# Pacing of the per-edge attention-score gathers on the GpSimd queue in the attention stage

A Trainium2 kernel in raw Bass, reviewed for correctness before it was run.

## The reference

~~~python
import numpy as np
import jax
import jax.numpy as jnp
def _softmax(x, axis=-1):
    return jax.nn.softmax(x, axis=axis)
def _gelu(x):
    return jax.nn.gelu(x, approximate=True)
def _silu(x):
    return jax.nn.silu(x)
def _sigmoid(x):
    return jax.nn.sigmoid(x)
def _layernorm(x, axis=-1, eps=1e-05):
    m = jnp.mean(x, axis=axis, keepdims=True)
    v = jnp.var(x, axis=axis, keepdims=True)
    return (x - m) / jnp.sqrt(v + eps)
def _scatter_add(tgt, idx, src, axis=0):
    return tgt.at[idx].add(src)
def _segment_sum(src, seg, n):
    return jax.ops.segment_sum(src, seg, n)
kernel_name = 'mk_gnn_ffn_d2_gnn_r8_13be2c'
def setup_inputs(seed: int=0):
    np.random.seed(seed)
    _w = jnp.asarray
    def _rec_inputs():
        import jax
        import jax.numpy as jnp
        _gk = jax.random.key(seed)
        x = -0.0003019 + 1 * jax.random.normal(jax.random.fold_in(_gk, 1), (2500, 1024), jnp.float32)
        src = jax.random.randint(jax.random.fold_in(_gk, 2), (40000,), 0, 2500, jnp.int32)
        dst = jnp.minimum((2500 * jax.random.uniform(jax.random.fold_in(_gk, 3), (40000,)) ** 2.0).astype(jnp.int32), 19999)
        _o = jnp.argsort(dst, stable=True)
        src = src[_o]
        dst = dst[_o]
        edge_weight = jax.random.uniform(jax.random.fold_in(_gk, 12), (40000,), jnp.float32, 0.0, 0.999998)
        return (x, src, dst, edge_weight)
    x, src, dst, edge_weight = _rec_inputs()
    def _L0_gnn_setup():
        import jax, jax.numpy as jnp
        import numpy as np
        N_NODES = 2500
        N_EDGES = 40000
        F_IN = 1024
        F_OUT = 1024
        key = jax.random.key(seed)
        k1, k2, k3, k4, k5 = jax.random.split(key, 5)
        x = jax.random.normal(k1, (N_NODES, F_IN), dtype=jnp.float32)
        std = 1.0 / np.sqrt(F_OUT)
        W = jax.random.uniform(k2, (F_IN, F_OUT), minval=-std, maxval=std, dtype=jnp.float32)
        edge_w = jax.random.uniform(k3, (N_EDGES,), dtype=jnp.float32)
        src = jax.random.randint(k4, (N_EDGES,), 0, N_NODES, dtype=jnp.int32)
        dst = jax.random.randint(k5, (N_EDGES,), 0, N_NODES, dtype=jnp.int32)
        return {'x': x, 'W': W, 'edge_w': edge_w, 'src': src, 'dst': dst}
    _L0_gnn_all = _L0_gnn_setup()
    _L0_gnn_in = {k: v for k, v in _L0_gnn_all.items() if k in ('W',)}
    del _L0_gnn_all
    def _L0_ffn_setup():
        import jax, jax.numpy as jnp
        import numpy as np
        LN_EPS = 1e-05
        def layer_norm(x, g, b):
            mu = jnp.mean(x, axis=-1, keepdims=True)
            var = jnp.mean(jnp.square(x - mu), axis=-1, keepdims=True)
            return (x - mu) * jax.lax.rsqrt(var + LN_EPS) * g + b
        def ternary_quant(w):
            scale = 1.0 / jnp.clip(jnp.mean(jnp.abs(w)), 1e-05)
            wq = jnp.clip(jnp.round(w * scale), -1.0, 1.0) / scale
            return w + jax.lax.stop_gradient(wq - w)
        key = jax.random.key(seed)
        ks = jax.random.split(key, 3)
        dim, hidden = (1024, 512)
        B, S = (8, 1024)
        x = jax.random.normal(ks[0], (B, S, dim), dtype=jnp.float32)
        w1 = jax.random.normal(ks[1], (hidden, dim), dtype=jnp.float32) * 0.02
        w2 = jax.random.normal(ks[2], (dim, hidden), dtype=jnp.float32) * 0.02
        return {'x': x, 'ln1_g': jnp.ones((dim,), jnp.float32), 'ln1_b': jnp.zeros((dim,), jnp.float32), 'w1': w1, 'b1': jnp.zeros((hidden,), jnp.float32), 'ln2_g': jnp.ones((hidden,), jnp.float32), 'ln2_b': jnp.zeros((hidden,), jnp.float32), 'w2': w2, 'b2': jnp.zeros((dim,), jnp.float32)}
    _L0_ffn_all = _L0_ffn_setup()
    _L0_ffn_in = {k: v for k, v in _L0_ffn_all.items() if k in ('ln1_g', 'ln1_b', 'w1', 'b1', 'ln2_g', 'ln2_b', 'w2', 'b2')}
    del _L0_ffn_all
    def _L1_gnn_setup():
        import jax, jax.numpy as jnp
        import numpy as np
        N, IN_FEAT, OUT_FEAT, HEADS, E = (2500, 1024, 256, 4, 40000)
        NEG_SLOPE = 0.2
        key = jax.random.key(seed)
        k1, k2, k3, k4, k5, k6 = jax.random.split(key, 6)
        h = jax.random.normal(k1, (N, IN_FEAT), dtype=jnp.float32)
        src = jax.random.randint(k2, (E,), 0, N, dtype=jnp.int32)
        dst = jax.random.randint(k3, (E,), 0, N, dtype=jnp.int32)
        W = jax.random.normal(k4, (HEADS, IN_FEAT, OUT_FEAT), dtype=jnp.float32) * (1.0 / np.sqrt(IN_FEAT))
        a_l = jax.random.normal(k5, (HEADS, OUT_FEAT), dtype=jnp.float32) * (1.0 / np.sqrt(OUT_FEAT))
        a_r = jax.random.normal(k6, (HEADS, OUT_FEAT), dtype=jnp.float32) * (1.0 / np.sqrt(OUT_FEAT))
        return {'h': h, 'W': W, 'a_l': a_l, 'a_r': a_r, 'src': src, 'dst': dst}
    _L1_gnn_all = _L1_gnn_setup()
    _L1_gnn_in = {k: v for k, v in _L1_gnn_all.items() if k in ('W', 'a_l', 'a_r')}
    del _L1_gnn_all
    def _L1_ffn_setup():
        import jax, jax.numpy as jnp
        import numpy as np
        D = 1024
        H = 256
        E = 8
        TOP_K = 2
        N_SHARED = 1
        B, S = (2, 1024)
        key = jax.random.key(seed)
        ks = jax.random.split(key, 12)
        sc = 0.02
        return {'hidden': jax.random.normal(ks[0], (B, S, D), jnp.float32), 'router_w': jax.random.normal(ks[1], (D, E), jnp.float32) * sc, 'router_b': jnp.zeros((E,), jnp.float32), 'sw1': jax.random.normal(ks[2], (D, H), jnp.float32) * sc, 'sb1': jnp.zeros((H,), jnp.float32), 'sw2': jax.random.normal(ks[3], (H, D), jnp.float32) * sc, 'sb2': jnp.zeros((D,), jnp.float32), 'rw1': jax.random.normal(ks[4], (E, D, H), jnp.float32) * sc, 'rb1': jnp.zeros((E, H), jnp.float32), 'rw2': jax.random.normal(ks[5], (E, H, D), jnp.float32) * sc, 'rb2': jnp.zeros((E, D), jnp.float32)}
    _L1_ffn_all = _L1_ffn_setup()
    _L1_ffn_in = {k: v for k, v in _L1_ffn_all.items() if k in ('router_w', 'router_b', 'sw1', 'sb1', 'sw2', 'sb2', 'rw1', 'rb1', 'rw2', 'rb2')}
    del _L1_ffn_all
    return {'x': x, 'src': src, 'dst': dst, 'edge_weight': edge_weight, 'L0_gnn_W': _L0_gnn_in['W'], 'L0_ffn_ln1_g': _L0_ffn_in['ln1_g'], 'L0_ffn_ln1_b': _L0_ffn_in['ln1_b'], 'L0_ffn_w1': _L0_ffn_in['w1'], 'L0_ffn_b1': _L0_ffn_in['b1'], 'L0_ffn_ln2_g': _L0_ffn_in['ln2_g'], 'L0_ffn_ln2_b': _L0_ffn_in['ln2_b'], 'L0_ffn_w2': _L0_ffn_in['w2'], 'L0_ffn_b2': _L0_ffn_in['b2'], 'L1_gnn_W': _L1_gnn_in['W'], 'L1_gnn_a_l': _L1_gnn_in['a_l'], 'L1_gnn_a_r': _L1_gnn_in['a_r'], 'L1_ffn_router_w': _L1_ffn_in['router_w'], 'L1_ffn_router_b': _L1_ffn_in['router_b'], 'L1_ffn_sw1': _L1_ffn_in['sw1'], 'L1_ffn_sb1': _L1_ffn_in['sb1'], 'L1_ffn_sw2': _L1_ffn_in['sw2'], 'L1_ffn_sb2': _L1_ffn_in['sb2'], 'L1_ffn_rw1': _L1_ffn_in['rw1'], 'L1_ffn_rb1': _L1_ffn_in['rb1'], 'L1_ffn_rw2': _L1_ffn_in['rw2'], 'L1_ffn_rb2': _L1_ffn_in['rb2']}
def reference(x, src, dst, edge_weight, L0_gnn_W, L0_ffn_ln1_g, L0_ffn_ln1_b, L0_ffn_w1, L0_ffn_b1, L0_ffn_ln2_g, L0_ffn_ln2_b, L0_ffn_w2, L0_ffn_b2, L1_gnn_W, L1_gnn_a_l, L1_gnn_a_r, L1_ffn_router_w, L1_ffn_router_b, L1_ffn_sw1, L1_ffn_sb1, L1_ffn_sw2, L1_ffn_sb2, L1_ffn_rw1, L1_ffn_rb1, L1_ffn_rw2, L1_ffn_rb2):
    import jax
    import jax.numpy as jnp
    def _L0_gnn_ref(x, W, edge_w, src, dst):
        import jax, jax.numpy as jnp
        import numpy as np
        N_NODES = 2500
        N_EDGES = 40000
        F_IN = 1024
        F_OUT = 1024
        support = jnp.matmul(x, W)
        messages = support[src] * edge_w[:, None]
        out = jax.ops.segment_sum(messages, dst, num_segments=N_NODES)
        return out
    def _L0_ffn_ref(x, ln1_g, ln1_b, w1, b1, ln2_g, ln2_b, w2, b2):
        import jax, jax.numpy as jnp
        import numpy as np
        LN_EPS = 1e-05
        def layer_norm(x, g, b):
            mu = jnp.mean(x, axis=-1, keepdims=True)
            var = jnp.mean(jnp.square(x - mu), axis=-1, keepdims=True)
            return (x - mu) * jax.lax.rsqrt(var + LN_EPS) * g + b
        def ternary_quant(w):
            scale = 1.0 / jnp.clip(jnp.mean(jnp.abs(w)), 1e-05)
            wq = jnp.clip(jnp.round(w * scale), -1.0, 1.0) / scale
            return w + jax.lax.stop_gradient(wq - w)
        h = layer_norm(x, ln1_g, ln1_b)
        h = jnp.einsum('bsd,hd->bsh', h, ternary_quant(w1)) + b1
        h = jax.nn.gelu(h, approximate=False)
        h = layer_norm(h, ln2_g, ln2_b)
        out = jnp.einsum('bsh,dh->bsd', h, ternary_quant(w2)) + b2
        return out
    def _L1_gnn_ref(h, W, a_l, a_r, src, dst):
        import jax, jax.numpy as jnp
        import numpy as np
        N, IN_FEAT, OUT_FEAT, HEADS, E = (2500, 1024, 256, 4, 40000)
        NEG_SLOPE = 0.2
        z = jnp.einsum('ni,hif->nhf', h, W)
        el = jnp.einsum('nhf,hf->nh', z, a_l)
        er = jnp.einsum('nhf,hf->nh', z, a_r)
        e = jax.nn.leaky_relu(el[src] + er[dst], NEG_SLOPE)
        m = jax.ops.segment_max(e, dst, num_segments=N)
        ex = jnp.exp(e - m[dst])
        s = jax.ops.segment_sum(ex, dst, num_segments=N)
        alpha = ex / s[dst]
        out = jax.ops.segment_sum(alpha[:, :, None] * z[src], dst, num_segments=N)
        return out.reshape(N, HEADS * OUT_FEAT)
    def _L1_ffn_ref(hidden, router_w, router_b, sw1, sb1, sw2, sb2, rw1, rb1, rw2, rb2):
        import jax, jax.numpy as jnp
        import numpy as np
        D = 1024
        H = 256
        E = 8
        TOP_K = 2
        N_SHARED = 1
        B, S = (2, 1024)
        b, s, d = hidden.shape
        T = b * s
        flat = hidden.reshape(T, d)
        router_logits = flat @ router_w + router_b
        router_probs = jax.nn.softmax(router_logits, axis=-1)
        topk_probs, topk_idx = jax.lax.top_k(router_probs, TOP_K)
        weights = jnp.zeros_like(router_probs).at[jnp.arange(T)[:, None], topk_idx].add(topk_probs)
        sh = jax.nn.gelu(flat @ sw1 + sb1, approximate=False)
        shared_out = (sh @ sw2 + sb2) / N_SHARED
        h1 = jax.nn.gelu(jnp.einsum('td,edh->teh', flat, rw1) + rb1[None], approximate=False)
        expert_out = jnp.einsum('teh,ehd->ted', h1, rw2) + rb2[None]
        mixed = jnp.einsum('ted,te->td', expert_out, weights)
        return (shared_out + mixed).reshape(b, s, d)
    x = x + _L0_gnn_ref(_layernorm(x, axis=-1), L0_gnn_W, edge_weight, src, dst)
    x = x + _L0_ffn_ref(_layernorm(x, axis=-1)[None], L0_ffn_ln1_g, L0_ffn_ln1_b, L0_ffn_w1, L0_ffn_b1, L0_ffn_ln2_g, L0_ffn_ln2_b, L0_ffn_w2, L0_ffn_b2)[0]
    x = x + _L1_gnn_ref(_layernorm(x, axis=-1), L1_gnn_W, L1_gnn_a_l, L1_gnn_a_r, src, dst)
    x = x + _L1_ffn_ref(_layernorm(x, axis=-1)[None], L1_ffn_router_w, L1_ffn_router_b, L1_ffn_sw1, L1_ffn_sb1, L1_ffn_sw2, L1_ffn_sb2, L1_ffn_rw1, L1_ffn_rb1, L1_ffn_rw2, L1_ffn_rb2)[0]
    return x
_drawn_inputs = setup_inputs
def setup_inputs(seed=0):
    import zlib
    import numpy as np
    out = dict(_drawn_inputs(seed))
    spreads = {'L0_ffn_ln1_g': (1.0, 0.2),
     'L0_ffn_ln1_b': (0.0, 0.476),
     'L0_ffn_b1': (0.0, 0.1),
     'L0_ffn_ln2_g': (1.0, 0.2),
     'L0_ffn_ln2_b': (0.0, 0.383),
     'L0_ffn_b2': (0.0, 0.1),
     'L1_ffn_router_b': (0.0, 0.8),
     'L1_ffn_sb1': (0.0, 0.729),
     'L1_ffn_sb2': (0.0, 0.1),
     'L1_ffn_rb1': (0.0, 0.8),
     'L1_ffn_rb2': (0.0, 0.422)}
    factors = {}
    for name, (base, spread) in spreads.items():
        noise = np.random.default_rng([zlib.crc32(name.encode()), seed]).standard_normal(out[name].shape)
        drawn = base * np.exp(spread * noise) if base else spread * noise
        out[name] = jnp.asarray(drawn.astype(out[name].dtype))
    for name, factor in factors.items():
        out[name] = (out[name] * factor).astype(out[name].dtype)
    return out
~~~

## The kernel before

This version passed the check below.

Parts that the change does not touch are left out, as marked.

~~~python
from contextlib import ExitStack
import concourse.bass as bass
from concourse import mybir
F32 = mybir.dt.float32
F32R = mybir.dt.float32r
BF16 = mybir.dt.bfloat16
I32 = mybir.dt.int32
U32 = mybir.dt.uint32
ALU = mybir.AluOpType
ACT = mybir.ActivationFunctionType
AX = mybir.AxisListType
P = 128
N_NODES = 2500
N_EDGES = 40000
D = 1024
KD = D // P
HALF = 512
EPS = 1e-5
NT = -(-N_NODES // P)
LAST = N_NODES - (NT - 1) * P
NPAD = NT * P
EP, EC = 125, 320
GT = 2
NG = (N_EDGES + NT * (GT * P - 1)) // (GT * P)
NE = NG * GT
LISTS = 4
HID = 512
KH = HID // P
HEADS = 4
HF = D // HEADS
SLOPE = 0.2
BIG = 1e30
FAR = 1e6
NATIVE = 3
AHEAD = 4
EXPERTS = 8
EH = 256
TOPK = 2
NPAIR = NT * TOPK
PG = (N_NODES * TOPK + EXPERTS * (GT * P - 1)) // (GT * P)
PG += PG % 2
PT = PG * GT
BATCH = 16
BATCHES = (BATCH,) * (NE // BATCH - 1) + (BATCH // 2, BATCH // 2)
NB = len(BATCHES)
BATCH_AT = tuple(sum(BATCHES[:b]) for b in range(NB))
BATCH_OF = tuple(b for b in range(NB) for _ in range(BATCHES[b]))
SPLIT_BEFORE = {max(0, at - 7): b for b, at in enumerate(BATCH_AT)}
TURN_BEFORE = {max(0, at - 5): b for b, at in enumerate(BATCH_AT)}
COPY_BEFORE = {max(0, at - 4): b for b, at in enumerate(BATCH_AT)}
PRODUCTS = 6 * KD
Z_FIRST = 80
FIRST_NORM = ((0, 3, 0), (3, 7, 2), (7, 13, 6), (13, 20, 12))
FIRST_STATS = {0: (3, 4), 1: (5, 6), 2: (7, 8), 3: (9, 10), 4: (11,), 5: (12,), 6: (13, 14), 7: (15,), 8: (16,),
               9: (17,), 10: (18,), 11: (19,)}
SECOND_NORM = ((0, 10, 16), (10, 20, 26))
PLACED = 124
SCATTERED = EC - PLACED
RING = 6
RANK_STEPS = ((0, 4), (4, 11), (11, NT))
FIRST_PLACED = 3
SORT_STEPS = NT + 3
LAST_PLACED = 26
# ... lines 64 to 109 left out
class Alloc:
# ... lines 111 to 117 left out
    def sb(self, name, shape, dt=F32):
        return self.ctx.enter_context(self.nc.sbuf_tensor(name, shape, dt))
    def psum(self, name, shape, dt=F32):
        return self.ctx.enter_context(self.nc.psum_tensor(name, shape, dt))
    def sem(self, name):
        self.sems.append(self.nc.alloc_semaphore(name))
# ... lines 124 to 130 left out
def stage_sort_and_project(nc, g):
    with ExitStack() as ctx:
# ... lines 133 to 192 left out
        SUMS, QUANTS, SCORES = 0, 8, 16
# ... lines 194 to 662 left out
def stage_first_ffn(nc, g):
    with ExitStack() as ctx:
# ... lines 665 to 691 left out
        STEPS = 2 * NT + 6
# ... lines 693 to 803 left out
            for s in range(STEPS):
                if s <= 3:
                    high(s)
                for k, (first, end, at) in enumerate(FIRST_NORM):
                    if at == s:
                        act.wait_ge(mv_ready, end)
                        s_.activation(std[:, first:end], mv[:, first:end, 1], ACT.Sqrt, bias=eps_eps[:, 0:1],
                                      scale=1.0 + EPS).then_inc(std_ready, 1)
                for k, (first, end, at) in enumerate(SECOND_NORM):
                    if at == s:
                        act.wait_ge(mv2_ready, end)
                        s_.activation(std2[:, first:end], mv2[:, first:end, 1], ACT.Sqrt,
                                      bias=g.eps[:, 0:1]).then_inc(std2_ready, 1)
                n = tile_of(s, 0)
                if n is not None:
                    act.wait_ge(rstd_ready, 1 + max(k for k in range(len(FIRST_NORM)) if FIRST_NORM[k][0] <= n))
                    at_least(act, turned_ready, n - 1)
                    s_.activation(rows[:, n % 2, :], g.x_all[:, n, :], ACT.Identity, bias=nmr[:, n:n + 1],
                                  scale=rstd[:, n:n + 1]).then_inc(rows_ready, 1)
                if s > 3:
                    high(s)
                n = tile_of(s, 4)
                if n is not None:
                    act.wait_ge(pre_ready, n + 1)
                    s_.activation(hidden[:, n, :], hidden[:, n, :], ACT.Gelu).then_inc(hidden_ready, 1)
                n = tile_of(s, 0, 1)
                if n is not None:
                    act.wait_ge(rstd2_ready, 1 if n < SECOND_NORM[0][1] else 2)
                    if n < 2:
                        act.wait_ge(turned_ready, NT)
                    at_least(act, turned2_ready, n - 1)
                    s_.activation(rows2[:, n % 2, :], hidden[:, n, :], ACT.Identity, bias=nmr2[:, n:n + 1],
                                  scale=rstd2[:, n:n + 1]).then_inc(rows2_ready, 1)
                n = tile_of(s, 2, 1)
                if n is not None:
                    act.wait_ge(turned2_ready, n + 1)
                    if n < 2:
                        act.wait_ge(h1_ready, NT - 1 + n)
                    at_least(act, h2_ready, n - 1)
                    s_.copy(hi2[:, n % 2].rearrange("p k n -> p (k n)"), turned[:, n % 2, :]).then_inc(hi2_ready, 1)
        @block.vector
        def _(dve):
            v = nc.vector
            st = Steps(dve, v_done)
            def first_stats(n):
                at_least(dve, mv_ready, n - 1)
                st.done(v.bn_stats(stats[:, n % 2, 0, :], g.x_all[:, n, 0:HALF]))
                st.link(v.bn_stats(stats[:, n % 2, 1, :], g.x_all[:, n, HALF:D]))
                v.bn_aggr(mv[:, n, :], stats[:, n % 2]).then_inc(mv_ready, 1)
            def scales(first, end, mv, std, rstd, nmr, ready):
                st.link(v.reciprocal(rstd[:, first:end], std[:, first:end]))
                v.scalar_tensor_tensor(out=nmr[:, first:end], in0=mv[:, first:end, 0], scalar=-1.0,
                                       in1=rstd[:, first:end], op0=ALU.mult, op1=ALU.mult).then_inc(ready, 1)
            v.memset(eps_eps[:], EPS * EPS)
            for n in range(FIRST_NORM[0][1]):
                first_stats(n)
            def shift_in_parts():
                dve.wait_ge(small_in, 64)
                st.done(v.tensor_copy(shift1_parts[:, 0, :], shift1[:]))
                st.link(v.tensor_copy(shift2_parts[:, 0, :], shift2[:]))
                v.tensor_tensor(shift1_parts[:, 1, :], shift1[:], shift1_parts[:, 0, :].bitcast(F32), ALU.subtract)
                v.tensor_tensor(shift2_parts[:, 1, :], shift2[:], shift2_parts[:, 0, :].bitcast(F32),
                                ALU.subtract).then_inc(shift_ready, 1)
            def low(s):
                n = tile_of(s, 2)
                if n is not None:
                    dve.wait_ge(hi_ready, n + 1)
                    v.tensor_tensor(lo[:, n % 2].rearrange("p k n -> p (k n)"), turned[:].rearrange("p h n -> p (h n)"),
                                    hi[:, n % 2].bitcast(F32).rearrange("p k n -> p (k n)"), ALU.subtract).then_inc(lo_ready, 1)
            for s in range(STEPS):
                if s <= 3:
                    low(s)
                for k, (first, end, at) in enumerate(FIRST_NORM):
                    if at == s:
                        dve.wait_ge(std_ready, k + 1)
                        scales(first, end, mv, std, rstd, nmr, rstd_ready)
                for k, (first, end, at) in enumerate(SECOND_NORM):
                    if at == s:
                        dve.wait_ge(std2_ready, k + 1)
                        scales(first, end, mv2, std2, rstd2, nmr2, rstd2_ready)
                if s == 0:
                    shift_in_parts()
                    dve.wait_ge(bias_summed, 1)
                    v.scalar_tensor_tensor(out=b1[:], in0=h1[:, 0, :], scalar=g.unit[:, 0:1], in1=b1[:], op0=ALU.mult,
                                           op1=ALU.add).then_inc(bias_ready, 1)
                if s == 2:
                    dve.wait_ge(bias_summed, 2)
                    dve.wait_ge(late_in, 32)
                    v.scalar_tensor_tensor(out=b2, in0=h2[:, 0].rearrange("p h n -> p (h n)"), scalar=g.unit[:, 1:2],
                                           in1=b2, op0=ALU.mult, op1=ALU.add).then_inc(bias_ready, 1)
                if s > 3:
                    low(s)
                n = tile_of(s, 3)
                if n is not None:
                    dve.wait_ge(h1_ready, n + 1)
                    if n == 0:
                        dve.wait_ge(bias_ready, 1)
                    v.scalar_tensor_tensor(out=hidden[:, n, :], in0=h1[:, n % 2, :], scalar=g.unit[:, 0:1], in1=b1[:],
                                           op0=ALU.mult, op1=ALU.add).then_inc(pre_ready, 1)
                n = tile_of(s, 5)
                if n is not None:
                    dve.wait_ge(hidden_ready, n + 1)
                    at_least(dve, mv2_ready, n - 1)
                    st.link(v.bn_stats(stats2[:, n % 2, 0, :], hidden[:, n, :]))
                    v.bn_aggr(mv2[:, n, :], stats2[:, n % 2, 0, :]).then_inc(mv2_ready, 1)
                for n in FIRST_STATS.get(s, ()):
                    first_stats(n)
                n = tile_of(s, 2, 1)
                if n is not None:
                    dve.wait_ge(hi2_ready, n + 1)
                    v.tensor_tensor(lo2[:, n % 2].rearrange("p k n -> p (k n)"), turned[:, n % 2, :],
                                    hi2[:, n % 2].bitcast(F32).rearrange("p k n -> p (k n)"), ALU.subtract).then_inc(lo2_ready, 1)
                n = tile_of(s, 4, 1)
                if n is not None:
                    dve.wait_ge(h2_ready, n + 1)
                    dve.wait_ge(shifted, n + 1)
                    v.scalar_tensor_tensor(out=g.x_all[:, n, :], in0=h2[:, n % 2].rearrange("p h n -> p (h n)"),
                                           scalar=g.unit[:, 1:2], in1=g.x_all[:, n, :], op0=ALU.mult,
                                           op1=ALU.add).then_inc(x_ready, 1)
                n = tile_of(s, 5, 1)
                if n is not None:
                    dve.wait_ge(x_ready, n + 1)
                    at_least(dve, x_mv_ready, n - 1)
                    st.done(v.bn_stats(stats3[:, n % 2, 0, :], g.x_all[:, n, 0:HALF]))
                    st.link(v.bn_stats(stats3[:, n % 2, 1, :], g.x_all[:, n, HALF:D]))
                    v.bn_aggr(g.node_mv[:, n, :], stats3[:, n % 2]).then_inc(x_mv_ready, 1)
def attention_turns():
    left = NT * PRODUCTS - Z_FIRST
    spread = NE - BATCHES[-1]
    done = Z_FIRST
    yield None, range(0, Z_FIRST)
    for n in range(NE):
        upto = Z_FIRST + min(left, left * (n + 1) // spread)
        yield n, range(done, upto)
        done = upto
def stage_attention(nc, g):
    with ExitStack() as ctx:
        a = Alloc(nc, ctx)
        sb = lambda n, s, dt=F32: a.sb(f"t_{n}", s, dt)
        sem = lambda n: a.sem(f"t_{n}")
        high_at = nc.sbuf_base
        w_hi = sb("w_hi", [P, KD, D], F32R)
        low_at = nc.sbuf_base
        w_lo = sb("w_lo", [P, KD, D], F32R)
        w_raw = nc.alloc_sbuf_tensor_at("t_w_raw", [P, KD, D], F32, offset=low_at)
        pair_bytes = 2 * 4 * KD * GT * P
        pair_hi = nc.alloc_sbuf_tensor_at("t_pair_hi", [P, 2, KD, GT * P], F32R, offset=high_at)
        pair_lo = nc.alloc_sbuf_tensor_at("t_pair_lo", [P, 2, KD, GT * P], F32R, offset=high_at + pair_bytes)
        zout = sb("zout", [P, 2, D])
        hi, lo = sb("hi", [P, 2, KD, P], F32R), sb("lo", [P, 2, KD, P], F32R)
        std, rstd, nmr = (sb(n, [P, NT]) for n in ("std", "rstd", "nmr"))
        minus_place = sb("minus_place", [P, NE])
        apart = sb("apart", [P, 8, P], F32R)
        never = sb("never", [P, HEADS, P], F32R)
        pick = sb("pick", [P, BATCH], F32R)
        el_parts = sb("el_parts", [P, 2, HEADS, 2, BATCH], F32R)
        el_rows = sb("el_rows", [P, 2, HEADS * P], F32R)
        largest, by_node = sb("largest", [P, 2, HEADS]), sb("by_node", [P, NT, HEADS])
        turned, z = a.psum("t_turned", [P, 2, HALF]), a.psum("t_z", [P, 2, HALF])
        masked, row_bank = a.psum("t_masked", [P, 3, HALF]), a.psum("t_row_bank", [P, HALF])
        PAIRS, SC = NT // GT, 4 * HEADS
        BLOCKS = tuple((n, min(P, NE - n)) for n in range(0, NE, P))
        place_turned = sb("place_turned", [P, len(BLOCKS), P], BF16)
        far = sb("far", [P, BATCH])
        score_rows = zout[0:SC, :, 0:GT * P]
        w_in = [sem(f"w_in{k}") for k in range(KD // 2)]
        xn_even, xn_odd = sem("xn_even"), sem("xn_odd")
        el_in = [sem(f"el_in{b}") for b in range(NB)]
        stored = [sem(f"stored{k}") for k in range(2)]
        (w_high, w_low, std_ready, rstd_ready, turned_back, scores_done, turned_ready, hi_ready, lo_ready, scores_ready,
         scores_kept, el_stored, apart_ready, pick_ready, parts_ready, rows_turned, rows_ready, masked_ready,
         taken, z_ready, z_kept, v_done, places_turned, places_kept, places_stored) = (sem(n) for n in (
             "w_high w_low std_ready rstd_ready turned_back scores_done turned_ready hi_ready lo_ready scores_ready "
             "scores_kept el_stored apart_ready pick_ready parts_ready rows_turned rows_ready masked_ready "
             "taken z_ready z_kept v_done places_turned places_kept places_stored").split())
        w_rows = g.W1.rearrange("h (c p) f -> c p h f", p=P)
        by_flat = by_node[:].rearrange("p t h -> p (t h)")
        def bank_of(count):
            return z if count < NT and count % 2 else turned
        block = ctx.enter_context(nc.Block())
        @block.sync
        def _(sp):
            for c in range(KD):
                sp.dma_start(w_raw[:, c, :].rearrange("p (h f) -> p h f", h=HEADS), w_rows[c]).then_inc(w_in[c // 2], 16)
            sp.wait_ge(places_kept, len(BLOCKS))
            for k, (n, count) in enumerate(BLOCKS):
                sp.dma_start(g.place_rows[n:n + count, :], place_turned[0:count, k, :]).then_inc(places_stored, 16)
            sp.wait_ge(scores_done, 1)
            sp.dma_start(g.el.rearrange("(t p) h -> p t h", p=P), g.scores[:, :, 0:HEADS]).then_inc(el_stored, 16)
            for t in range(NT):
                sp.wait_ge(z_kept, 2 * t + 2)
                sp.dma_start(g.z1[t * P:(t + 1) * P, :], zout[:, t % 2, :]).then_inc(stored[t % 2], 16)
            for k in range(2):
                sp.wait_ge(stored[k], 16 * (NT // 2))
            sp.wait_ge(places_stored, 16 * len(BLOCKS))
        @block.gpsimd
        def _(pool):
            q = nc.gpsimd
            pool.wait_ge(el_stored, 16)
            for n in range(NE):
                q.indirect_dma_start(
                    out=g.edge_el[:, n, :], out_offset=None, in_=g.el,
                    in_offset=bass.IndirectOffsetOnAxis(ap=g.src[:, n:n + 1], axis=0),
                ).then_inc(el_in[BATCH_OF[n]], 16)
        @block.tensor
        def _(pe):
            t = nc.tensor
            def turn_tile(n, count):
                if count < NT:
                    pe.wait_ge((xn_even, xn_odd)[n % 2], n // 2 + 1)
                at_least(pe, lo_ready, count if count >= NT else count - 1)
                bank = bank_of(count)
                for c in range(KD):
                    tr = t.transpose(bank[:, c // 4, (c % 4) * P:(c % 4 + 1) * P],
                                     g.x_all[:, n, c * P:(c + 1) * P], g.ident[:])
                tr.then_inc(turned_ready, 1)
            def score_pair(i):
                k = i % 2
                pe.wait_ge(hi_ready, GT * (i + 1))
                pe.wait_ge(lo_ready, GT * (i + 1))
                at_least(pe, scores_kept, i - 1)
                for c in range(KD):
                    for m, part in enumerate((pair_hi, pair_lo)):
                        mm = t.matmul(masked[0:SC, k, 0:GT * P], g.att[:, c, :], part[:, k, c, :],
                                      start=c == 0 and m == 0, stop=c == KD - 1 and m == 1)
                mm.then_inc(scores_ready, 1)
            def turn_scores(i):
                pe.wait_ge(scores_kept, i + 1)
                pe.wait_ge(places_kept, len(BLOCKS))
                for q in range(GT):
                    n = GT * i + q
                    tr = t.transpose(row_bank[:, n * SC:(n + 1) * SC], score_rows[:, i % 2, q * P:(q + 1) * P],
                                     g.ident[0:SC, 0:SC])
                tr.then_inc(turned_back, 1)
            for k, (n, count) in enumerate(BLOCKS):
                tr = t.transpose(row_bank[0:count, k * P:(k + 1) * P], g.place[:, n:n + count], g.ident[:])
            tr.then_inc(places_turned, 1)
            for i in range(PAIRS + 2):
                if i < PAIRS:
                    turn_tile(GT * i, GT * i)
                    turn_tile(GT * i + 1, GT * i + 1)
                if 1 <= i <= PAIRS:
                    score_pair(i - 1)
                if i >= 2:
                    turn_scores(i - 2)
            def z_product(j):
                n, h, c, part = j // PRODUCTS, j // (PRODUCTS // 2) % 2, j // 3 % KD, j % 3
                k = n % 2
                if j % PRODUCTS == 0:
                    pe.wait_ge(hi_ready, NT + n + 1)
                    pe.wait_ge(lo_ready, NT + n + 1)
                if j % (PRODUCTS // 2) == 0:
                    at_least(pe, z_kept, 2 * n + h - 1)
                if n == 0 and h == 0 and part == 0:
                    pe.wait_ge(w_high, c // 2 + 1)
                    pe.wait_ge(w_low, c + 1)
                left, right = ((hi, w_hi), (hi, w_lo), (lo, w_hi))[part]
                mm = t.matmul(z[:, h, :], left[:, k, c, :], right[:, c, h * HALF:(h + 1) * HALF],
                              start=c == 0 and part == 0, stop=c == KD - 1 and part == 2)
                if (j + 1) % (PRODUCTS // 2) == 0:
                    mm.then_inc(z_ready, 1)
                if j % PRODUCTS == PRODUCTS // 2 and n + 1 < NT:
                    turn_tile(n + 1, NT + n + 1)
            def turn_rows(b):
                pe.wait_ge(parts_ready, b + 1)
                at_least(pe, rows_ready, b)
                for h in range(HEADS):
                    tr = t.transpose(row_bank[0:2 * BATCH, h * P:(h + 1) * P],
                                     el_parts[:, b % 2, h].bitcast(F32).rearrange("p a n -> p (a n)"), g.ident[:])
                tr.then_inc(rows_turned, 1)
            def mask_chunk(n):
                b = BATCH_OF[n]
                if n == BATCH_AT[b]:
                    pe.wait_ge(rows_ready, b + 1)
                pe.wait_ge(apart_ready, n + 1)
                at_least(pe, taken, n - 2)
                t.matmul(masked[:, n % 3, :], apart[:, n % 8, :], never[:].rearrange("p h n -> p (h n)"),
                         start=True, stop=False)
                t.matmul(masked[:, n % 3, :], pick[:, n - BATCH_AT[b]:n - BATCH_AT[b] + 1].to_broadcast([P, P]), el_rows[:, b % 2, :], start=False, stop=True).then_inc(masked_ready, 1)
            turn_tile(0, NT)
            pe.wait_ge(scores_done, 1)
            for n, products in attention_turns():
                if n == 0:
                    pe.wait_ge(pick_ready, 1)
                if n is not None:
                    if n in TURN_BEFORE:
                        turn_rows(TURN_BEFORE[n])
                    mask_chunk(n)
                for j in products:
                    z_product(j)
        @block.scalar
        def _(act):
            s = nc.scalar
            def high(n, count):
                act.wait_ge(turned_ready, count + 1)
                if count < NT:
                    at_least(act, scores_ready, n // GT - 1)
                    s.copy(pair_hi[:, n // GT % 2, :, n % GT * P:(n % GT + 1) * P],
                           bank_of(count)[:].rearrange("p h (c n) -> p (h c) n", n=P)).then_inc(hi_ready, 1)
                else:
                    at_least(act, z_ready, 2 * (n - 1))
                    s.copy(hi[:, n % 2].rearrange("p k n -> p (k n)"),
                           bank_of(count)[:].rearrange("p h n -> p (h n)")).then_inc(hi_ready, 1)
            def normed(n):
                s.activation(g.x_all[:, n, :], g.x_all[:, n, :], ACT.Identity, bias=nmr[:, n:n + 1],
                             scale=rstd[:, n:n + 1]).then_inc(xn_odd, 1)
            s.activation(std[:], g.node_mv[:, :, 1], ACT.Sqrt, bias=g.eps[:, 0:1]).then_inc(std_ready, 1)
            act.wait_ge(rstd_ready, 1)
            normed(1)
            for i in range(PAIRS):
                high(GT * i, GT * i)
                if i + 1 < PAIRS:
                    normed(GT * (i + 1) + 1)
                high(GT * i + 1, GT * i + 1)
            act.wait_ge(scores_ready, PAIRS)
            for k in range(KD // 2):
                if k == 1:
                    high(0, NT)
                act.wait_ge(w_in[k], 32)
                s.copy(w_hi[:, 2 * k:2 * k + 2, :], w_raw[:, 2 * k:2 * k + 2, :]).then_inc(w_high, 1)
            def keep(j):
                n, h = j // PRODUCTS, j // (PRODUCTS // 2) % 2
                act.wait_ge(z_ready, 2 * n + h + 1)
                at_least(act, stored[n % 2], 16 * (n // 2))
                s.copy(zout[:, n % 2, h * HALF:(h + 1) * HALF], z[:, h, :]).then_inc(z_kept, 1)
            def set_apart(n):
                at_least(act, masked_ready, n - 7)
                s.activation(apart[:, n % 8, :], g.iota1[:], ACT.Square,
                             bias=minus_place[:, n:n + 1]).then_inc(apart_ready, 1)
            def rows(b):
                act.wait_ge(rows_turned, b + 1)
                at_least(act, masked_ready, BATCH_AT[b - 1] if b else 0)
                s.copy(el_rows[0:2 * BATCH, b % 2, :], row_bank[0:2 * BATCH, :]).then_inc(rows_ready, 1)
            act.wait_ge(pick_ready, 1)
            ahead = 5
            for n, products in attention_turns():
                if n is None:
                    for i in range(ahead):
                        set_apart(i)
                else:
                    if n in COPY_BEFORE:
                        rows(COPY_BEFORE[n])
                    if n + ahead < NE:
                        set_apart(n + ahead)
                for j in products:
                    if j % PRODUCTS == PRODUCTS // 2 and j // PRODUCTS + 1 < NT:
                        high(j // PRODUCTS + 1, NT + j // PRODUCTS + 1)
                    if (j + 1) % (PRODUCTS // 2) == 0:
                        keep(j)
        @block.vector
        def _(dve):
            v = nc.vector
            st = Steps(dve, v_done)
            def low(n, count):
                dve.wait_ge(hi_ready, count + 1)
                if count < NT:
                    tokens = slice(n % GT * P, (n % GT + 1) * P)
                    at_least(dve, scores_ready, n // GT - 1)
                    v.tensor_tensor(pair_lo[:, n // GT % 2, :, tokens], bank_of(count)[:].rearrange("p h (c n) -> p (h c) n", n=P),
                                    pair_hi[:, n // GT % 2, :, tokens].bitcast(F32), ALU.subtract).then_inc(lo_ready, 1)
                    return
                v.tensor_tensor(lo[:, n % 2].rearrange("p k n -> p (k n)"), bank_of(count)[:].rearrange("p h n -> p (h n)"),
                                hi[:, n % 2].bitcast(F32).rearrange("p k n -> p (k n)"), ALU.subtract).then_inc(lo_ready, 1)
            dve.wait_ge(std_ready, 1)
            st.link(v.reciprocal(rstd[:], std[:]))
            v.scalar_tensor_tensor(out=nmr[:], in0=g.node_mv[:, :, 0], scalar=-1.0, in1=rstd[:], op0=ALU.mult,
                                   op1=ALU.mult).then_inc(rstd_ready, 1)
            def normed(n):
                v.tensor_scalar(g.x_all[:, n, :], g.x_all[:, n, :], rstd[:, n:n + 1], nmr[:, n:n + 1], ALU.mult,
                                ALU.add).then_inc(xn_even, 1)
            def keep_scores(i):
                dve.wait_ge(scores_ready, i + 1)
                at_least(dve, turned_back, i - 1)
                v.tensor_copy(score_rows[:, i % 2, :], masked[0:SC, i % 2, 0:GT * P]).then_inc(scores_kept, 1)
            dve.wait_ge(rstd_ready, 1)
            normed(0)
            dve.wait_ge(places_turned, 1)
            for k, (n, count) in enumerate(BLOCKS):
                v.tensor_copy(place_turned[0:count, k, :], row_bank[0:count, k * P:(k + 1) * P]).then_inc(places_kept, 1)
            for i in range(PAIRS):
                low(GT * i, GT * i)
                if i + 1 < PAIRS:
                    normed(GT * (i + 1))
                low(GT * i + 1, GT * i + 1)
                if i:
                    keep_scores(i - 1)
            keep_scores(PAIRS - 1)
            dve.wait_ge(turned_back, PAIRS)
            back = row_bank[:, 0:NT * SC].rearrange("p (t s) -> p t s", t=NT)
            st.link(v.tensor_copy(g.scores[:], back[:, :, 0:2 * HEADS]))
            v.tensor_tensor(g.scores[:], g.scores[:], back[:, :, 2 * HEADS:SC], ALU.add).then_inc(scores_done, 1)
            for c in range(KD):
                if c == 1:
                    low(0, NT)
                dve.wait_ge(w_high, c // 2 + 1)
                dve.wait_ge(w_in[c // 2], 32)
                v.tensor_tensor(w_lo[:, c, :], w_raw[:, c, :], w_hi[:, c, :].bitcast(F32), ALU.subtract).then_inc(w_low, 1)
            v.tensor_scalar(minus_place[:], g.place[:], -1.0, None, ALU.mult)
            v.memset(by_node[:], -BIG)
            v.memset(g.sums[:], 0.0)
            v.tensor_tensor(pick[:], g.ident[:, 0:BATCH], g.ident[:, BATCH:2 * BATCH], ALU.add)
# ... lines 1205 to 1211 left out
            def parts(b):
                size = BATCHES[b]
                dve.wait_ge(el_in[b], 16 * size)
                at_least(dve, rows_turned, b - 1)
                chunks = slice(BATCH_AT[b], BATCH_AT[b] + size)
                edges = g.edge_el[:, chunks, :]
                whole = edges.rearrange("p n h -> p h n")
# ... lines 1219 to 1466 left out
def stage_shared_expert(nc, g):
    with ExitStack() as ctx:
# ... lines 1469 to 1486 left out
        PAIRS = NT // GT
# ... lines 1488 to 1494 left out
        STEPS = PAIRS + 3
# ... lines 1496 to 1729 left out
def stage_route(nc, g):
    with ExitStack() as ctx:
# ... lines 1732 to 1734 left out
        NEAR = 2 * GT
        SPARE = EXPERTS * NEAR
        ALL = NPAIR + SPARE
# ... lines 1738 to 1769 left out
        STEP = 8
        PAIR_STEPS = NPAIR // STEP
        ORDER = (0, *range(PAIR_STEPS, ALL // STEP), *range(1, PAIR_STEPS))
# ... lines 1773 to 1943 left out
def stage_experts(nc, g):
    with ExitStack() as ctx:
# ... lines 1946 to 1964 left out
        PART = KD // 2
# ... lines 1966 to 2159 left out
def build(nc, x, src, dst, edge_weight, W0, ln1_g, ln1_b, w1, b1, ln2_g, ln2_b, w2, b2, W1, a_l, a_r,
          router_w, router_b, sw1, sb1, sw2, sb2, rw1, rb1, rw2, rb2, out):
    def scratch(name, shape):
        return nc.dram_tensor(name, shape, F32, kind="Internal").ap()
    g = Named(
# ... lines 2165 to 2169 left out
        place_rows=nc.dram_tensor("place_rows", [NE, P], BF16, kind="Internal").ap(),
        x2=scratch("x2_rows", [NPAD, D]), xn3=scratch("xn3_rows", [NPAD, D]),
    )
    with ExitStack() as ctx:
# ... lines 2174 to 2200 left out
        with nc.sbuf_tensor("x_all", [P, NT, D], F32) as x_all:
# ... lines 2202 to 2209 left out
        with nc.sbuf_tensor("raw1_all", [P, EXPERTS * KD * EH], F32) as raw1_all:
# ... lines 2211 to 2213 left out
_INS = ['x', 'src', 'dst', 'edge_weight', 'L0_gnn_W', 'L0_ffn_ln1_g', 'L0_ffn_ln1_b', 'L0_ffn_w1', 'L0_ffn_b1', 'L0_ffn_ln2_g', 'L0_ffn_ln2_b', 'L0_ffn_w2', 'L0_ffn_b2', 'L1_gnn_W', 'L1_gnn_a_l', 'L1_gnn_a_r', 'L1_ffn_router_w', 'L1_ffn_router_b', 'L1_ffn_sw1', 'L1_ffn_sb1', 'L1_ffn_sw2', 'L1_ffn_sb2', 'L1_ffn_rw1', 'L1_ffn_rb1', 'L1_ffn_rw2', 'L1_ffn_rb2']
_OUTS = [((2500, 1024), 'float32')]
def kernel(**inputs):
# ... lines 2217 to 2222 left out
    for name in _INS:
        a = _np.ascontiguousarray(inputs[name])
        arrays[f"in_{name}_dram"] = a
        args.append(nc.dram_tensor(f"in_{name}_dram", a.shape, _mybir.dt.from_np(a.dtype), kind="ExternalInput").ap())
    for i, (shape, dtype) in enumerate(_OUTS):
        dt = _mybir.dt.from_np(_np.dtype(dtype))
        args.append(nc.dram_tensor(f"out_{i}_dram", shape, dt, kind="ExternalOutput").ap())
# ... lines 2230 to 2234 left out
~~~

## The change

The attention stage gathers, for each of the 352 edge chunks, the `el` scores of the chunk's source nodes from DRAM into `g.edge_el`. The change limits how far the GpSimd queue runs ahead: before it issues gather `n`, it waits until gather `n - 2` has completed, so that at most two indirect gathers are outstanding. It reuses the per-batch `el_in` semaphores and works out the target count from the chunk's place in its batch. The consumer on the Vector engine still waits for a whole batch.

~~~diff
--- before.py
+++ after.py
@@ -1000,8 +1000,11 @@
         def _(pool):
             q = nc.gpsimd
             pool.wait_ge(el_stored, 16)
             for n in range(NE):
+                if n >= 2:
+                    b = BATCH_OF[n - 2]
+                    pool.wait_ge(el_in[b], 16 * (n - 1 - BATCH_AT[b]))
                 q.indirect_dma_start(
                     out=g.edge_el[:, n, :], out_offset=None, in_=g.el,
                     in_offset=bass.IndirectOffsetOnAxis(ap=g.src[:, n:n + 1], axis=0),
                 ).then_inc(el_in[BATCH_OF[n]], 16)
~~~

## The check

The check is the build for the chip, then a run in the instruction-level simulator with its race detector on. The run must end, and the outputs must be finite and agree with the reference within bounds. The ways it can end:

A. it passes
B. a data race: two accesses to the same memory (SBUF, PSUM or DRAM) that nothing orders, a PSUM bank conflict among them
C. a semaphore race: a wait that different increments can meet, or an increment or clear that is not ordered with a wait and can change what the wait sees
D. deadlock or hang: instructions wait on each other for ever, whether the build finds the cycle, the simulator stops, or the run times out
E. NaN or inf turns up in an output or on the way
F. wrong values: finite, but they differ from the reference by more than the check allows
G. a read of memory that was never written or still holds another tile's data, or an access out of bounds
H. the build refuses the kernel: no space, an operand or instruction that the hardware rules do not allow, or a check of the builder such as low-precision accumulation
I. the chip stops the program with an error

## The review, before the run

Only the GpSimd loop of `stage_attention` changes. The questions are whether the new waits can be met, what they prove, and whether the consumers still see complete data.

**Sizes.** `NG = (40000 + 20*255)//256 = 176`, so `NE = 352`. `BATCHES` is 21 batches of 16 and two of 8, so `NB = 23`. Each `el_in[b]` receives 16 per gather and ends at 256 or 128.

**Target arithmetic.** With m = n - 2 in batch b, the completed count including m is m - BATCH_AT[b] + 1 = n - 1 - BATCH_AT[b], which is what the code uses. At n = 2 the wait is `el_in[0] >= 16`. At n = 17, m = 15 and the wait is `el_in[0] >= 256`. At n = 18, m = 16 and the wait is `el_in[1] >= 16`. There is no off-by-one.

**Deadlock.** Gather n - 2 was issued earlier by the same engine and depends only on `el_stored`, `g.src` and `g.el`. Each target is at most what the issued gathers deliver. Nothing blocks for ever.

**Data.** Each gather writes its own column `g.edge_el[:, n, :]`. The reader, `parts(b)`, still has `dve.wait_ge(el_in[b], 16 * size)`, the full total of the batch, so every gather must have landed. Reads of `g.el` follow `pool.wait_ge(el_stored, 16)`. Shapes, dtypes and numerics are untouched.

**What the new wait proves.** Before gather n is issued, gathers n - 2 and n - 1 may both be in flight. When they are in one batch, both increment the same `el_in[b]`. Take n = 2: gathers 0 and 1 are outstanding, each adding 16 to `el_in[0]`, and the wait asks for 16. Gather 0 can meet it, gather 1 can meet it, or a mixture such as 9 from one and 7 from the other can. At n = 3, if the first wait was met by gather 1, the ambiguity carries on.

There are 350 new waits. The 22 at batch boundaries are unambiguous, because gather n - 1 then counts on the next semaphore. The other 328 have two outstanding contributors and a threshold that only one of them needs to fill.

Being on the GpSimd queue does not save this. The Trainium skill's page "DMA: Bandwidth & Descriptors" says a transfer's 16 increments come from separately finishing engines. It adds that with two transfers in flight on one semaphore, a wait for the earlier one's count can pass before that transfer has landed, and it advises one semaphore per slot in flight.

The rest of this stage keeps to that discipline. `w_in[c // 2]` is waited on only at 32, its full total. `stored[n % 2]` has one store in flight per semaphore, since `zout` reuse gates the next. `places_stored` is waited on at its total. `xn_even` and `xn_odd` are split so that each has a single producing engine. `el_in` itself was made one semaphore per batch and waited on only at the batch total. The new intermediate waits are the first in the visible code to break this.

No data depends on the wait, since it only paces issue, so values would be correct whichever gather met it. A detector that checks semaphore waits themselves need not care about that: the count does not identify the increments. The change would pass only if the detector treats gathers on one queue as completing in order, or ignores waits that protect no memory.

**Other failures.** No new memory access, PSUM use or operand is added, so a memory race, NaN, an uninitialised read and a build refusal are all unlikely. Slower gathers delay only the Vector engine's batch waits.

Least trusted: `pool.wait_ge(el_in[b], 16 * (n - 1 - BATCH_AT[b]))`, from its first execution at n = 2.

Chances: A 19%, B 3%, C 73%, D 2%, E 0.5%, F 0.5%, G 0.5%, H 1%, I 0.5%.

Forecast: C.

## The result

The version failed with a semaphore race.

~~~text
SemaphoreRace: Pool (I-9179) waits for semaphore $107 t_el_in0 >= 16, which can be met by Pool (I-9173) (incremented it to 16) and also by Pool (I-9176) (incremented it to 32): on hardware the wait may pass after either.
~~~

## The repair

A later version passed the same check. Against the failing version:

~~~diff
--- before.py
+++ after.py
@@ -43,18 +43,19 @@
 BATCH = 16
 BATCHES = (BATCH,) * (NE // BATCH - 1) + (BATCH // 2, BATCH // 2)
 NB = len(BATCHES)
 BATCH_AT = tuple(sum(BATCHES[:b]) for b in range(NB))
 BATCH_OF = tuple(b for b in range(NB) for _ in range(BATCHES[b]))
 SPLIT_BEFORE = {max(0, at - 7): b for b, at in enumerate(BATCH_AT)}
 TURN_BEFORE = {max(0, at - 5): b for b, at in enumerate(BATCH_AT)}
 COPY_BEFORE = {max(0, at - 4): b for b, at in enumerate(BATCH_AT)}
 PRODUCTS = 6 * KD
+EL_RING = 2
 Z_FIRST = 80
 FIRST_NORM = ((0, 3, 0), (3, 7, 2), (7, 13, 6), (13, 20, 12))
 FIRST_STATS = {0: (3, 4), 1: (5, 6), 2: (7, 8), 3: (9, 10), 4: (11,), 5: (12,), 6: (13, 14), 7: (15,), 8: (16,),
                9: (17,), 10: (18,), 11: (19,)}
 SECOND_NORM = ((0, 10, 16), (10, 20, 26))
 PLACED = 124
 SCATTERED = EC - PLACED
 RING = 6
 RANK_STEPS = ((0, 4), (4, 11), (11, NT))
@@ -962,19 +963,19 @@
         turned, z = a.psum("t_turned", [P, 2, HALF]), a.psum("t_z", [P, 2, HALF])
         masked, row_bank = a.psum("t_masked", [P, 3, HALF]), a.psum("t_row_bank", [P, HALF])
         PAIRS, SC = NT // GT, 4 * HEADS
         BLOCKS = tuple((n, min(P, NE - n)) for n in range(0, NE, P))
         place_turned = sb("place_turned", [P, len(BLOCKS), P], BF16)
         far = sb("far", [P, BATCH])
         score_rows = zout[0:SC, :, 0:GT * P]
         w_in = [sem(f"w_in{k}") for k in range(KD // 2)]
         xn_even, xn_odd = sem("xn_even"), sem("xn_odd")
-        el_in = [sem(f"el_in{b}") for b in range(NB)]
+        el_in = [sem(f"el_in{k}") for k in range(EL_RING)]
         stored = [sem(f"stored{k}") for k in range(2)]
         (w_high, w_low, std_ready, rstd_ready, turned_back, scores_done, turned_ready, hi_ready, lo_ready, scores_ready,
          scores_kept, el_stored, apart_ready, pick_ready, parts_ready, rows_turned, rows_ready, masked_ready,
          taken, z_ready, z_kept, v_done, places_turned, places_kept, places_stored) = (sem(n) for n in (
              "w_high w_low std_ready rstd_ready turned_back scores_done turned_ready hi_ready lo_ready scores_ready "
              "scores_kept el_stored apart_ready pick_ready parts_ready rows_turned rows_ready masked_ready "
              "taken z_ready z_kept v_done places_turned places_kept places_stored").split())
         w_rows = g.W1.rearrange("h (c p) f -> c p h f", p=P)
         by_flat = by_node[:].rearrange("p t h -> p (t h)")
@@ -995,25 +996,23 @@
                 sp.dma_start(g.z1[t * P:(t + 1) * P, :], zout[:, t % 2, :]).then_inc(stored[t % 2], 16)
             for k in range(2):
                 sp.wait_ge(stored[k], 16 * (NT // 2))
             sp.wait_ge(places_stored, 16 * len(BLOCKS))
         @block.gpsimd
         def _(pool):
             q = nc.gpsimd
             pool.wait_ge(el_stored, 16)
             for n in range(NE):
-                if n >= 2:
-                    b = BATCH_OF[n - 2]
-                    pool.wait_ge(el_in[b], 16 * (n - 1 - BATCH_AT[b]))
+                at_least(pool, el_in[n % EL_RING], n // EL_RING * 16)
                 q.indirect_dma_start(
                     out=g.edge_el[:, n, :], out_offset=None, in_=g.el,
                     in_offset=bass.IndirectOffsetOnAxis(ap=g.src[:, n:n + 1], axis=0),
-                ).then_inc(el_in[BATCH_OF[n]], 16)
+                ).then_inc(el_in[n % EL_RING], 16)
         @block.tensor
         def _(pe):
             t = nc.tensor
             def turn_tile(n, count):
                 if count < NT:
                     pe.wait_ge((xn_even, xn_odd)[n % 2], n // 2 + 1)
                 at_least(pe, lo_ready, count if count >= NT else count - 1)
                 bank = bank_of(count)
                 for c in range(KD):
@@ -1208,19 +1207,20 @@
             for k in range(2):
                 v.tensor_scalar(el_rows[:, k, :].rearrange("p (h n) -> p h n", h=HEADS),
                                 g.ident[:].unsqueeze(1).to_broadcast([P, HEADS, P]), 0.0, None, ALU.mult)
             v.tensor_scalar(never[:, 0, :], g.ident[:], -BIG, None, ALU.mult)
             for h in range(1, HEADS):
                 ins = v.tensor_scalar(never[:, h, :], g.ident[:], -BIG, None, ALU.mult)
             ins.then_inc(pick_ready, 1)
             def parts(b):
                 size = BATCHES[b]
-                dve.wait_ge(el_in[b], 16 * size)
+                for k in range(EL_RING):
+                    dve.wait_ge(el_in[k], (BATCH_AT[b] + size) // EL_RING * 16)
                 at_least(dve, rows_turned, b - 1)
                 chunks = slice(BATCH_AT[b], BATCH_AT[b] + size)
                 edges = g.edge_el[:, chunks, :]
                 whole = edges.rearrange("p n h -> p h n")
                 st.link(v.tensor_scalar(far[:, 0:size], g.place[:, chunks], 0.0, -FAR, ALU.is_equal, ALU.mult))
                 st.link(v.tensor_tensor(edges, edges, far[:, 0:size].unsqueeze(2).to_broadcast([P, size, HEADS]), ALU.add))
                 st.link(v.tensor_copy(el_parts[:, b % 2, :, 0, 0:size], whole))
                 v.tensor_tensor(el_parts[:, b % 2, :, 1, 0:size], whole, el_parts[:, b % 2, :, 0, 0:size].bitcast(F32),
                                 ALU.subtract).then_inc(parts_ready, 1)
~~~

## Which parts matter

Each of these was run through the same check:

- only the part of the repair at lines 52 to 52 (from `Z_FIRST = 80`) of the failing version: failed with a semaphore race, as before
- the repair without its part at lines 971 to 971 (from `el_in = [sem(f"el_in{b}") for b in range(NB)]`) of the failing version: passed the check
- the repair without its part at lines 1004 to 1006 (from `if n >= 2:`) of the failing version: was refused by the build ("IndexError: list index out of range /   line 2235, in kernel: build(nc, *args) /   line 2211, in build: stage_attention(nc, g)")
- the repair without its part at lines 1010 to 1010 (from `).then_inc(el_in[BATCH_OF[n]], 16)`) of the failing version: was refused by the build ("IndexError: list index out of range /   line 2233, in kernel: build(nc, *args) /   line 2209, in build: stage_attention(nc, g)")
- the repair without its part at lines 1217 to 1217 (from `dve.wait_ge(el_in[b], 16 * size)`) of the failing version: was refused by the build ("IndexError: list index out of range /   line 2208, in build: stage_attention(nc, g) /   line 1155, in stage_attention: @block.vector")

## Why

The fault is the new pair of lines in the GpSimd loop:

`b = BATCH_OF[n - 2]`
`pool.wait_ge(el_in[b], 16 * (n - 1 - BATCH_AT[b]))`

Gather n-2 and gather n-1 can both be outstanding when this wait runs. Within one batch both increment the same semaphore, through `.then_inc(el_in[BATCH_OF[n]], 16)`. The wait asks for a count that includes gather n-2, but a count does not say which gather supplied it.

The message fits the first execution of the wait. A target of 16 on `el_in[0]` needs n - 1 = 1, so n = 2. By then the loop has issued gathers 0 and 1, each adding 16 to `el_in[0]`. In issue order the first takes the semaphore to 16 and the second to 32, which are the two values the tool prints. Nothing holds gather 1's increments back until all of gather 0's have landed, so "the wait may pass after either".

The kernel before, which is the failing version without these three lines, passed. Its only visible wait on `el_in` asks for a whole batch's total, which every gather of the batch must help to fill.

The repair gives gather n the semaphore `el_in[n % EL_RING]` with `EL_RING = 2`, and first waits for `n // EL_RING * 16` on that same semaphore. At n = 2 that is 16 on `el_in[0]`, to which only gather 0 has added; gather 1 counts on `el_in[1]`. In general the target is everything issued so far on that semaphore, so only one set of increments can meet it. At most one gather is outstanding per semaphore and two overall. That is a cure: the wait now proves that gather n-2 has landed.

The consumer had to change with it. `parts(b)` now waits on both semaphores for `(BATCH_AT[b] + size) // EL_RING * 16`. All batch starts and sizes are even, so each semaphore carries exactly half: 128 for batch 0 and 2816 after the last. All of these targets but the last are now intermediate values of a semaphore that keeps counting. They identify particular gathers only because the Pool wait keeps increments on one semaphore in sequence. By this reading, the ring without that wait would make them ambiguous (not run).

The part runs settle less than they seem to:
- Adding only the constant at line 52 fails as before, so it does nothing alone.
- Leaving out the shorter list at line 971 still passes. Its length has no part in the cure; entries beyond the first two go unused.
- Leaving out the wait (lines 1004 to 1006), the increment (line 1010) or the consumer's wait (line 1217) ends in an IndexError. Each old line indexes by batch, up to 22, into a list of two. These runs show that the lines must move together once the list is short. They do not show which one alone removes the race, because none was run with the long list.

The message names one wait. By the arithmetic the same ambiguity stands at every wait where gathers n-2 and n-1 share a batch, but no run shows the others. The body of `at_least` is left out; that it waits for its target, and skips a target of zero, is inferred from its uses.

## On a chip

The wait would be just as ambiguous on a chip: the Trainium skill's page "DMA: Bandwidth & Descriptors" says that with two DMAs in flight on one semaphore, the earlier one's count can be reached before it has landed. In the code shown, the wait only paces issue, and `parts(b)` still waits for the whole batch total, so the harm would be looser pacing rather than wrong data; no chip run is shown.

## The review in hindsight

The review named the cause and the right letter. The deciding step was to take n = 2 with numbers: "gathers 0 and 1 are outstanding, each adding 16 to `el_in[0]`, and the wait asks for 16." The tool's message reports exactly that case.

It also kept two questions apart, whether data depends on the wait and whether the wait identifies its increments. So it did not let the harmless data path talk it out of the forecast.

One small flaw stands. It says the 328 ambiguous waits "have two outstanding contributors". Its own mixture of 9 and 7 would let the wait at n = 2 pass with gathers 0 and 1 both unfinished, and then three are outstanding once gather 2 is issued. Two is the intended number, not a bound that the wait enforces. The forecast does not rest on it.

## What to carry to other kernels

When a wait is added at an intermediate value of a DMA semaphore, list every transfer that may be outstanding on that semaphore at that moment. If the count can be reached before the one it was written for has landed, the wait does not prove that it has, even if all were issued from one queue in order. One way to keep at most k transfers in flight is to use k semaphores in rotation, and before each reuse to have the issuing queue wait for everything issued on that semaphore. Then recompute each consumer's target, because the semaphores no longer count per batch.
